# Regrouping the K=64 matmuls of the gated delta-rule chunk step by head parity, with key/query products and state products sharing PSUM tiles

A Trainium2 kernel in Tile, reviewed for correctness before it was run.

## The reference

~~~python
import numpy as np
import jax
import jax.numpy as jnp
def _softmax(x, axis=-1):
    return jax.nn.softmax(x, axis=axis)
def _gelu(x):
    return jax.nn.gelu(x, approximate=True)
def _silu(x):
    return jax.nn.silu(x)
def _sigmoid(x):
    return jax.nn.sigmoid(x)
def _layernorm(x, axis=-1, eps=1e-05):
    m = jnp.mean(x, axis=axis, keepdims=True)
    v = jnp.var(x, axis=axis, keepdims=True)
    return (x - m) / jnp.sqrt(v + eps)
def _scatter_add(tgt, idx, src, axis=0):
    return tgt.at[idx].add(src)
def _segment_sum(src, seg, n):
    return jax.ops.segment_sum(src, seg, n)
kernel_name = 'mk_seq_preln_d2_jaxref_r8_d94889'
def setup_inputs(seed: int=0):
    np.random.seed(seed)
    _w = jnp.asarray
    def _L0_attn_setup():
        import jax, jax.numpy as jnp
        import numpy as np
        B, T, D = (2, 512, 128)
        H, DK, DV, K = (16, 64, 128, 4)
        EPS = 1e-06
        def _causal_conv_silu(x, w):
            Kw = w.shape[1]
            xp = jnp.pad(x, ((0, 0), (Kw - 1, 0), (0, 0)))
            y = sum((w[:, j] * xp[:, j:j + x.shape[1], :] for j in range(Kw)))
            return jax.nn.silu(y)
        def _l2_norm(x, eps=EPS):
            n = jnp.sqrt(jnp.sum(x * x, axis=-1, keepdims=True))
            return x / jnp.maximum(n, eps)
        def _rms_norm(x, eps=EPS):
            x32 = x.astype(jnp.float32)
            ms = jnp.mean(x32 * x32, axis=-1, keepdims=True)
            return x32 * jax.lax.rsqrt(ms + eps)
        def _gdn_recurrence(q, k, v, alpha, beta):
            def step(S, inp):
                q_t, k_t, v_t, a_t, b_t = inp
                kS = jnp.einsum('bhd,bhdv->bhv', k_t, S)
                kkS = jnp.einsum('bhd,bhv->bhdv', k_t, kS)
                S = a_t[..., None, None] * (S - b_t[..., None, None] * kkS) + jnp.einsum('bhd,bhv->bhdv', k_t, v_t)
                o_t = jnp.einsum('bhdv,bhd->bhv', S, q_t)
                return (S, o_t)
            S0 = jnp.zeros((q.shape[0], H, DK, DV), dtype=jnp.float32)
            tm = lambda a: jnp.moveaxis(a, 1, 0)
            S, o = jax.lax.scan(step, S0, (tm(q), tm(k), tm(v), tm(alpha), tm(beta)))
            return (jnp.moveaxis(o, 0, 1), S)
        key = jax.random.key(seed)
        ks = jax.random.split(key, 13)
        s = lambda d: 1.0 / np.sqrt(d)
        inp = {'x': jax.random.normal(ks[0], (B, T, D), dtype=jnp.float32), 'Wq': jax.random.normal(ks[1], (H * DK, D), dtype=jnp.float32) * s(D), 'Wk': jax.random.normal(ks[2], (H * DK, D), dtype=jnp.float32) * s(D), 'Wv': jax.random.normal(ks[3], (H * DV, D), dtype=jnp.float32) * s(D), 'Wb': jax.random.normal(ks[4], (H, D), dtype=jnp.float32) * s(D), 'Wa': jax.random.normal(ks[5], (H, D), dtype=jnp.float32) * s(D), 'A_log': jax.random.normal(ks[6], (H,), dtype=jnp.float32) * 0.5, 'dt_bias': jax.random.normal(ks[7], (H,), dtype=jnp.float32) * 0.5, 'Wo': jax.random.normal(ks[8], (D, H * DV), dtype=jnp.float32) * s(H * DV), 'conv_q': jax.random.normal(ks[9], (H * DK, K), dtype=jnp.float32) * s(K), 'conv_k': jax.random.normal(ks[10], (H * DK, K), dtype=jnp.float32) * s(K), 'conv_v': jax.random.normal(ks[11], (H * DV, K), dtype=jnp.float32) * s(K)}
        return inp
    _L0_attn_in = _L0_attn_setup()
    def _L0_ffn_setup():
        import jax, jax.numpy as jnp
        import numpy as np
        key = jax.random.key(seed)
        kx, kw = jax.random.split(key)
        x = jax.random.normal(kx, (32, 512, 128), dtype=jnp.float32)
        weight = jax.random.normal(kw, (128, 128), dtype=jnp.float32) * 0.01
        return {'x': x, 'weight': weight}
    _L0_ffn_in = _L0_ffn_setup()
    def _L1_attn_setup():
        import jax, jax.numpy as jnp
        import numpy as np
        B, S, DIN, DIM = (1, 512, 128, 128)
        NH, NKV = (16, 4)
        HD = DIM // NH
        GS = NH // NKV
        key = jax.random.key(seed)
        ks = jax.random.split(key, 5)
        def w(k, shape, fan_in):
            return jax.random.normal(k, shape, jnp.float32) * fan_in ** (-0.5)
        return {'x': jax.random.normal(ks[0], (B, S, DIN), jnp.float32), 'wq': w(ks[1], (DIM, DIN), DIN), 'wk': w(ks[2], (NKV * HD, DIN), DIN), 'wv': w(ks[3], (NKV * HD, DIN), DIN), 'wo': w(ks[4], (DIM, DIM), DIM)}
    _L1_attn_in = _L1_attn_setup()
    def _L1_ffn_setup():
        import jax, jax.numpy as jnp
        import numpy as np
        B, L, D, E, K, DFF = (2, 256, 128, 8, 2, 512)
        key = jax.random.key(seed)
        kx, kr, kg, ku, kd = jax.random.split(key, 5)
        scale = 0.02
        return {'x': jax.random.normal(kx, (B, L, D), dtype=jnp.float32), 'Wr': jax.random.normal(kr, (E, D), dtype=jnp.float32) * scale, 'Wg': jax.random.normal(kg, (E, DFF, D), dtype=jnp.float32) * scale, 'Wu': jax.random.normal(ku, (E, DFF, D), dtype=jnp.float32) * scale, 'Wd': jax.random.normal(kd, (E, D, DFF), dtype=jnp.float32) * scale}
    _L1_ffn_in = _L1_ffn_setup()
    _d = {'L0_attn_x': _L0_attn_in['x'], 'L0_attn_Wq': _L0_attn_in['Wq'], 'L0_attn_Wk': _L0_attn_in['Wk'], 'L0_attn_Wv': _L0_attn_in['Wv'], 'L0_attn_Wb': _L0_attn_in['Wb'], 'L0_attn_Wa': _L0_attn_in['Wa'], 'L0_attn_A_log': _L0_attn_in['A_log'], 'L0_attn_dt_bias': _L0_attn_in['dt_bias'], 'L0_attn_Wo': _L0_attn_in['Wo'], 'L0_attn_conv_q': _L0_attn_in['conv_q'], 'L0_attn_conv_k': _L0_attn_in['conv_k'], 'L0_attn_conv_v': _L0_attn_in['conv_v'], 'L0_ffn_weight': _L0_ffn_in['weight'], 'L1_attn_wq': _L1_attn_in['wq'], 'L1_attn_wk': _L1_attn_in['wk'], 'L1_attn_wv': _L1_attn_in['wv'], 'L1_attn_wo': _L1_attn_in['wo'], 'L1_ffn_Wr': _L1_ffn_in['Wr'], 'L1_ffn_Wg': _L1_ffn_in['Wg'], 'L1_ffn_Wu': _L1_ffn_in['Wu'], 'L1_ffn_Wd': _L1_ffn_in['Wd']}
    _x0 = _d['L0_attn_x']
    _d['L0_attn_x'] = jax.random.normal(jax.random.fold_in(jax.random.key(seed), 1), (8, 256, 128), dtype=_x0.dtype)
    del _x0
    return _d
def reference(L0_attn_x, L0_attn_Wq, L0_attn_Wk, L0_attn_Wv, L0_attn_Wb, L0_attn_Wa, L0_attn_A_log, L0_attn_dt_bias, L0_attn_Wo, L0_attn_conv_q, L0_attn_conv_k, L0_attn_conv_v, L0_ffn_weight, L1_attn_wq, L1_attn_wk, L1_attn_wv, L1_attn_wo, L1_ffn_Wr, L1_ffn_Wg, L1_ffn_Wu, L1_ffn_Wd):
    def _L0_attn_ref(x, Wq, Wk, Wv, Wb, Wa, A_log, dt_bias, Wo, conv_q, conv_k, conv_v):
        import jax, jax.numpy as jnp
        import numpy as np
        B, T, D = (2, 512, 128)
        H, DK, DV, K = (16, 64, 128, 4)
        EPS = 1e-06
        def _causal_conv_silu(x, w):
            Kw = w.shape[1]
            xp = jnp.pad(x, ((0, 0), (Kw - 1, 0), (0, 0)))
            y = sum((w[:, j] * xp[:, j:j + x.shape[1], :] for j in range(Kw)))
            return jax.nn.silu(y)
        def _l2_norm(x, eps=EPS):
            n = jnp.sqrt(jnp.sum(x * x, axis=-1, keepdims=True))
            return x / jnp.maximum(n, eps)
        def _rms_norm(x, eps=EPS):
            x32 = x.astype(jnp.float32)
            ms = jnp.mean(x32 * x32, axis=-1, keepdims=True)
            return x32 * jax.lax.rsqrt(ms + eps)
        def _gdn_recurrence(q, k, v, alpha, beta):
            def step(S, inp):
                q_t, k_t, v_t, a_t, b_t = inp
                kS = jnp.einsum('bhd,bhdv->bhv', k_t, S)
                kkS = jnp.einsum('bhd,bhv->bhdv', k_t, kS)
                S = a_t[..., None, None] * (S - b_t[..., None, None] * kkS) + jnp.einsum('bhd,bhv->bhdv', k_t, v_t)
                o_t = jnp.einsum('bhdv,bhd->bhv', S, q_t)
                return (S, o_t)
            S0 = jnp.zeros((q.shape[0], H, DK, DV), dtype=jnp.float32)
            tm = lambda a: jnp.moveaxis(a, 1, 0)
            S, o = jax.lax.scan(step, S0, (tm(q), tm(k), tm(v), tm(alpha), tm(beta)))
            return (jnp.moveaxis(o, 0, 1), S)
        Bx, Tx = (x.shape[0], x.shape[1])
        q = _causal_conv_silu(x @ Wq.T, conv_q).reshape(Bx, Tx, H, DK)
        k = _causal_conv_silu(x @ Wk.T, conv_k).reshape(Bx, Tx, H, DK)
        v = _causal_conv_silu(x @ Wv.T, conv_v).reshape(Bx, Tx, H, DV)
        q = _l2_norm(q)
        k = _l2_norm(k)
        a_lin = (x @ Wa.T).astype(jnp.float32)
        alpha = jnp.exp(-jnp.exp(A_log) * jax.nn.softplus(a_lin + dt_bias))
        beta = 2.0 * jax.nn.sigmoid(x @ Wb.T)
        o, _S = _gdn_recurrence(q.astype(jnp.float32), k.astype(jnp.float32), v.astype(jnp.float32), alpha, beta)
        o = _rms_norm(o).astype(x.dtype).reshape(Bx, Tx, H * DV)
        return o @ Wo.T
    def _L0_ffn_ref(x, weight):
        import jax, jax.numpy as jnp
        import numpy as np
        b_weight = jnp.sign(weight)
        return jnp.einsum('bsi,oi->bso', x, b_weight)
    def _L1_attn_ref(x, wq, wk, wv, wo):
        import jax, jax.numpy as jnp
        import numpy as np
        B, S, DIN, DIM = (1, 512, 128, 128)
        NH, NKV = (16, 4)
        HD = DIM // NH
        GS = NH // NKV
        b, s, _ = x.shape
        q = (x @ wq.T).reshape(b, s, NKV, GS, HD)
        k = (x @ wk.T).reshape(b, s, NKV, HD)
        v = (x @ wv.T).reshape(b, s, NKV, HD)
        scale = jnp.asarray(HD ** 0.5, x.dtype)
        att = jnp.einsum('bsgmd,btgd->bgmst', q, k) / scale
        causal = jnp.triu(jnp.ones((s, s), bool), 1)
        att = jnp.where(causal, -jnp.inf, att)
        att = jax.nn.softmax(att, axis=-1)
        ctx = jnp.einsum('bgmst,btgd->bsgmd', att, v).reshape(b, s, DIM)
        return ctx @ wo.T
    def _L1_ffn_ref(x, Wr, Wg, Wu, Wd):
        import jax, jax.numpy as jnp
        import numpy as np
        B, L, D, E, K, DFF = (2, 256, 128, 8, 2, 512)
        Bb, Ll, Dd = x.shape
        T = Bb * Ll
        xt = x.reshape(T, Dd)
        logits = jnp.einsum('td,ed->te', xt, Wr)
        scores = jax.nn.softmax(logits, axis=-1)
        k_scores, k_ids = jax.lax.top_k(scores, K)
        eps = jnp.finfo(x.dtype).eps
        k_w = k_scores / (k_scores.sum(axis=-1, keepdims=True) + eps)
        combine = jnp.sum(jax.nn.one_hot(k_ids, E, dtype=x.dtype) * k_w[..., None], axis=1)
        g = jnp.einsum('td,efd->etf', xt, Wg)
        u = jnp.einsum('td,efd->etf', xt, Wu)
        h = jax.nn.relu(g) * u
        out_e = jnp.einsum('etf,edf->etd', h, Wd)
        out = jnp.einsum('te,etd->td', combine, out_e)
        return out.reshape(Bb, Ll, Dd)
    x = L0_attn_x
    x = x + _L0_attn_ref(_layernorm(x, axis=-1), L0_attn_Wq, L0_attn_Wk, L0_attn_Wv, L0_attn_Wb, L0_attn_Wa, L0_attn_A_log, L0_attn_dt_bias, L0_attn_Wo, L0_attn_conv_q, L0_attn_conv_k, L0_attn_conv_v)
    x = x + _L0_ffn_ref(_layernorm(x, axis=-1), L0_ffn_weight)
    x = x + _L1_attn_ref(_layernorm(x, axis=-1), L1_attn_wq, L1_attn_wk, L1_attn_wv, L1_attn_wo)
    x = x + _L1_ffn_ref(_layernorm(x, axis=-1), L1_ffn_Wr, L1_ffn_Wg, L1_ffn_Wu, L1_ffn_Wd)
    return x
~~~

## The kernel before

This version failed with a data race:

~~~text
PsumBankConflict: PSUM bank conflict (core 0): PE WRITE(kk0_0_0_0_430) and the earlier PE WRITE(kk0_0_0_0_430) both use PSUM bank 6, partitions 0-31, and nothing orders them: the earlier instruction is PE instruction #79 and engine PE is only synchronized with PE instructions through #74. PSUM collision: two Tensor Engine matmuls from different row tiles (stationary operands at SBUF partitions 0 and 64, tiling mode 64x128) write the same PSUM bank quadrant (partitions 0-127 and 0-127) without ordering. The PE array runs different row tiles of one tiling mode concurrently; on trn2 this is NRT error 1004 (PSUM_COLLISION) at 4 or more fp32 columns per matmul and silently wrong sums at 1-2 columns. Order the two with a semaphore wait, or put them on different banks. (neuron-cc's scheduler fences such pairs, in a pass concourse does not run; Tile serializes the accesses to each PSUM bank.)
Prior Instruction I-431 :  PE Matmult out=[dt.float32@kk0_0_0_0_430_set:[[512, 128], [1, 128]]] in=[dt.float32@kq0_0_250_set:[[2048, 64], [1, 128]], dt.float32@kq0_0_250_set:[[2048, 64], [1, 128]]] start_tensor_calc=True stop_tensor_calc=True tile_size=(64, 128) tile_position=(0, 0) 
Current Instruction I-432 :  PE Matmult out=[dt.float32@kk0_0_0_0_430_set+128:[[512, 128], [1, 128]]] in=[dt.float32@kq0_0_250_set+131072:[[2048, 64], [1, 128]], dt.float32@kq0_0_250_set+131072:[[2048, 64], [1, 128]]] start_tensor_calc=True stop_tensor_calc=True tile_size=(64, 128) tile_position=(64, 0) 
~~~

~~~python
from contextlib import ExitStack
import numpy as np
import concourse.bass as bass
import concourse.tile as tile
from concourse import mybir
from concourse._compat import with_exitstack
F32 = mybir.dt.float32
AF = mybir.ActivationFunctionType
ALU = mybir.AluOpType
AX = mybir.AxisListType
PSUM = bass.MemoryType.PSUM
P = 128
B, T, D = 8, 256, 128
NT = B * T // P
H, DK, DV, KW = 16, 64, 128, 4
HU = 8
NU = H // HU
NP = HU // 2
NKV, GS, HD = 4, 4, 8
E, DFF = 8, 512
NF = DFF // P
TG = 4
LEVELS = (1, 2, 4, 8, 16, 32, 64)
NEG = -1e30
C_ID, C_LE, C_GT, C_ONE, C_LVL = 0, 1, 2, 3, 4
C_CAUSAL = C_LVL + len(LEVELS)
C_SEL = C_CAUSAL + 2
N_CONST = C_SEL + 1
def constants():
    r = np.arange(P)
    row, col = r[:, None], r[None, :]
    c = np.zeros((P, N_CONST, P), np.float32)
    c[:, C_ID] = row == col
    c[:, C_LE] = row <= col
    c[:, C_GT] = row > col
    c[:, C_ONE] = 1.0
    for i, s in enumerate(LEVELS):
        c[:, C_LVL + i] = (row // (2 * s) == col // (2 * s)) & (row % (2 * s) < s) & (col % (2 * s) >= s)
    c[:, C_CAUSAL + 1] = np.where(col <= row, 0.0, NEG)
    sel = np.zeros((P, NP, HU), np.float32)
    for h in range(HU):
        sel[h % 2 * DK : (h % 2 + 1) * DK, h // 2, h] = 1.0
    c[:, C_SEL, : NP * HU] = sel.reshape(P, NP * HU)
    back = np.ascontiguousarray(sel.transpose(2, 1, 0))
    return c, back
@with_exitstack
def block_kernel(ctx: ExitStack, tc: tile.TileContext, a, out):
    nc = tc.nc
    mm = nc.tensor.matmul
    cp = ctx.enter_context(tc.tile_pool(name="const", bufs=1))
    x = cp.tile([P, NT, D], F32, name="x")
    x_in = a["x"].rearrange("(n p) d -> p n d", p=P)
    x_out = out.rearrange("(n p) d -> p n d", p=P)
    for q in range(4):
        nc.sync.dma_start(x[:, 4 * q : 4 * q + 4, :], x_in[:, 4 * q : 4 * q + 4, :])
    cst = cp.tile([P, N_CONST, P], F32, name="cst")
    nc.scalar.dma_start(cst, a["cst"])
    wab = cp.tile([P, 2 * H], F32, name="wab")
    nc.scalar.dma_start(wab, a["wab"])
    gate = cp.tile([P, 2, H], F32, name="gate")
    nc.scalar.dma_start(gate[:, 0, :], a["A_log"].partition_broadcast(P))
    nc.scalar.dma_start(gate[:, 1, :], a["dt_bias"].partition_broadcast(P))
    back = cp.tile([HU, NP, P], F32, name="back")
    nc.scalar.dma_start(back, a["back"])
    conv = cp.tile([P, 32, KW], F32, name="conv")
    nc.sync.dma_start(conv, a["conv"])
    def const(i):
        return cst[:, i, :]
    ident, le, gt, ones = const(C_ID), const(C_LE), const(C_GT), const(C_ONE)
    epsln = cp.tile([P, 1], F32, name="epsln")
    nc.gpsimd.memset(epsln, 1e-5)
    epsrms = cp.tile([P, 1], F32, name="epsrms")
    nc.gpsimd.memset(epsrms, 1e-6)
    def over_heads(m):
        return m.unsqueeze(1).to_broadcast([P, 4, P])
    def over_cols(v, n=P):
        return v.unsqueeze(2).to_broadcast([P, v.shape[1], n])
    def layernorm_T(t0, dst, sp, pp, tag):
        st = sp.tile([P, TG, 6], F32, tag="ln_st", name=f"st{tag}")
        mv = sp.tile([P, TG, 2], F32, tag="ln_mv", name=f"mv{tag}")
        rstd = sp.tile([P, TG], F32, tag="ln_rstd", name=f"rstd{tag}")
        xn = sp.tile([P, TG, D], F32, tag="ln_xn", name=f"xn{tag}")
        for j in range(TG):
            nc.vector.bn_stats(st[:, j, :], x[:, t0 + j, :])
            nc.vector.bn_aggr(mv[:, j, :], st[:, j, :])
        nc.scalar.activation(rstd, mv[:, :, 1], AF.Sqrt, bias=epsln)
        nc.vector.reciprocal(rstd, rstd)
        for j in range(TG):
            nc.vector.tensor_scalar(
                xn[:, j, :], x[:, t0 + j, :], mv[:, j, 0:1], rstd[:, j : j + 1], ALU.subtract, ALU.mult
            )
        ps = pp.tile([P, TG, P], F32, tag="ps", name=f"lnps{tag}")
        for j in range(TG):
            nc.tensor.transpose(ps[:, j, :], xn[:, j, :], ident)
        nc.scalar.copy(dst, ps.rearrange("p n t -> p (n t)"))
    with (
        tc.tile_pool(name="g_w", bufs=1) as wp,
        tc.tile_pool(name="g_s", bufs=2) as sp,
        tc.tile_pool(name="g_b", bufs=2) as bp,
        tc.tile_pool(name="g_g", bufs=2) as gp,
        tc.tile_pool(name="g_pa", bufs=2, space=PSUM) as pa,
        tc.tile_pool(name="g_pp", bufs=6, space=PSUM) as pp,
    ):
        w = wp.tile([P, 4096], F32, name="w")
        for q in range(4):
            nc.sync.dma_start(w[:, 1024 * q : 1024 * (q + 1)], a["wqkv"][:, 1024 * q : 1024 * (q + 1)])
        wo = wp.tile([P, H, D], F32, name="wo")
        nc.sync.dma_start(wo, a["wo"])
        xT = wp.tile([P, NT * P], F32, name="xT")
        for q in range(4):
            layernorm_T(4 * q, xT[:, 512 * q : 512 * (q + 1)], sp, pp, f"a{q}")
        la = wp.tile([P, NT, H], F32, name="la")
        nb = wp.tile([P, NT, H], F32, name="nb")
        pin = wp.tile([P, NT, H], F32, name="pin")
        dec = wp.tile([P, NT, H], F32, name="dec")
        nbp = wp.tile([P, NT, H], F32, name="nbp")
        ps = pp.tile([P, NT, 2 * H], F32, tag="ps", name="gateps")
        for t in range(NT):
            mm(ps[:, t, :], xT[:, t * P : (t + 1) * P], wab, start=True, stop=True)
        z = gp.tile([P, NT, H], F32, tag="rla", name="gate_z")
        e = gp.tile([P, NT, H], F32, tag="bd", name="gate_e")
        u = gp.tile([P, NT, H], F32, tag="at", name="gate_u")
        r = gp.tile([P, NT, H], F32, tag="f", name="gate_r")
        negA = wp.tile([P, H], F32, name="negA")
        def over_tiles(v):
            return v.unsqueeze(1).to_broadcast([P, NT, H])
        nc.vector.tensor_tensor(z, ps[:, :, 0:H], over_tiles(gate[:, 1, :]), ALU.add)
        nc.scalar.activation(nb, ps[:, :, H : 2 * H], AF.Exp, scale=-1.0)
        nc.vector.tensor_scalar(nb, nb, 1.0, None, ALU.add)
        nc.vector.reciprocal(nb, nb)
        nc.vector.tensor_scalar(nb, nb, -2.0, None, ALU.mult)
        nc.vector.scalar_tensor_tensor(e, z, -1.0, z, ALU.mult, ALU.min)
        nc.scalar.activation(e, e, AF.Exp)
        nc.scalar.activation(negA, gate[:, 0, :], AF.Exp)
        nc.vector.tensor_scalar(negA, negA, -1.0, None, ALU.mult)
        nc.vector.tensor_scalar(u, e, 1.0, None, ALU.add)
        nc.vector.scalar_tensor_tensor(e, u, -1.0, e, ALU.add, ALU.subtract)
        nc.vector.reciprocal(r, u)
        nc.vector.tensor_tensor(e, e, r, ALU.mult)
        nc.scalar.activation(u, u, AF.Ln)
        nc.vector.tensor_tensor(u, u, e, ALU.subtract)
        nc.vector.scalar_tensor_tensor(u, z, 0.0, u, ALU.max, ALU.add)
        nc.vector.tensor_tensor(la, u, over_tiles(negA), ALU.mult)
        ps = pp.tile([P, 2, NT, H], F32, tag="ps", name="prodps")
        mm(ps[:, 0], le, la, start=True, stop=True)
        mm(ps[:, 1], gt, la, start=True, stop=True)
        nc.scalar.activation(pin, ps[:, 0], AF.Exp)
        nc.scalar.activation(dec, ps[:, 1], AF.Exp)
        nc.vector.tensor_tensor(nbp, nb, pin, ALU.mult)
        def projected(b, i0, i1, dst, tag):
            ps = pa.tile([P, 2, T], F32, tag="pa", name=f"proj{tag}")
            y = sp.tile([P, 2, T], F32, tag="y", name=f"y{tag}", bufs=3)
            for j, i in enumerate((i0, i1)):
                mm(ps[:, j, :], w[:, i * P : (i + 1) * P], xT[:, b * T : (b + 1) * T], start=True, stop=True)
            for j, i in enumerate((i0, i1)):
                nc.scalar.activation(y[:, j, :], ps[:, j, :], AF.Copy, scale=conv[:, i, KW - 1 : KW])
                for s in range(1, KW):
                    nc.vector.scalar_tensor_tensor(
                        y[:, j, s:],
                        ps[:, j, : T - s],
                        conv[:, i, KW - 1 - s : KW - s],
                        y[:, j, s:],
                        ALU.mult,
                        ALU.add,
                    )
            nc.scalar.activation(dst, y, AF.Silu)
        def keys_values(b, n):
            tag = f"{b}_{n}"
            kq = bp.tile([P, NP, 2, T], F32, tag="kq", name=f"kq{tag}")
            vt = bp.tile([P, 2, HU, DV], F32, tag="vt", name=f"vt{tag}")
            kt = bp.tile([P, HU * DK], F32, tag="kt", name=f"kt{tag}")
            ssps = pp.tile([HU, 2 * T], F32, tag="ps", name=f"ss{tag}")
            for i in range(NP):
                projected(b, 8 + NP * n + i, NP * n + i, kq[:, i], f"{tag}_{i}")
                sq = sp.tile([P, 2 * T], F32, tag="sq", name=f"sq{tag}_{i}")
                nc.scalar.activation(sq, kq[:, i].rearrange("p s t -> p (s t)"), AF.Square)
                mm(ssps, const(C_SEL)[:, i * HU : (i + 1) * HU], sq, start=(i == 0), stop=(i == NP - 1))
            rn = sp.tile([HU, 2 * T], F32, tag="rn", name=f"rn{tag}")
            nc.vector.tensor_scalar(rn, ssps, 1e-12, None, ALU.max)
            for i in range(NP):
                vT = sp.tile([P, 2, T], F32, tag="vT", name=f"vT{tag}_{i}")
                h = HU * n + 2 * i
                projected(b, 16 + h, 17 + h, vT, f"v{tag}_{i}")
                ps = pa.tile([P, 2, 2, DV], F32, tag="pa", name=f"vps{tag}_{i}")
                for c in range(2):
                    for j in range(2):
                        nc.tensor.transpose(ps[:, c, j, :], vT[:, j, c * P : (c + 1) * P], ident)
                nc.scalar.copy(vt[:, :, 2 * i : 2 * i + 2, :], ps)
            nc.scalar.activation(rn, rn, AF.Sqrt)
            nc.vector.reciprocal(rn, rn)
            for i in range(NP):
                ps = pa.tile([P, 2 * T], F32, tag="pa", name=f"rb{tag}_{i}")
                mm(ps, back[:, i, :], rn, start=True, stop=True)
                f = kq[:, i].rearrange("p s t -> p (s t)")
                nc.vector.tensor_tensor(f, ps, f, ALU.mult)
            ps = pa.tile([P, NP, P], F32, tag="pa", name=f"kt{tag}")
            for i in range(NP):
                nc.tensor.transpose(ps[:, i, :], kq[:, i, 0, 0:P], ident)
            nc.scalar.copy(kt, ps.rearrange("p i d -> p (i d)"))
            return kq, vt, kt
        def group(b, c, n, g, kq, vt, kt, S, o, ss):
            t = 2 * b + c
            tag = f"{b}_{c}_{n}_{g}"
            cols = slice(c * P, (c + 1) * P)
            hs = slice(4 * g, 4 * g + 4)
            ha = slice(HU * n + 4 * g, HU * n + 4 * g + 4)
            def quad(mats, name, shape=(4, P)):
                ps = pp.tile([P, *shape], F32, tag="ps", name=f"{name}{tag}")
                for h in range(4):
                    dst, lhsT, rhs = mats(ps, h)
                    mm(dst, lhsT, rhs, start=True, stop=True)
                return ps
            def sb(name, bufs=None):
                kw = {} if bufs is None else {"bufs": bufs}
                return gp.tile([P, 4, P], F32, tag=name, name=f"{name}{tag}", **kw)
            def rows(h):
                return slice(DK * (h % 2), DK * (h % 2 + 1))
            def k_of(h):
                return kq[rows(h), 2 * g + h // 2, 0, cols]
            def q_of(h):
                return kq[rows(h), 2 * g + h // 2, 1, cols]
            rla = sb("rla")
            nc.gpsimd.tensor_tensor(rla, over_heads(le), over_cols(la[:, t, ha]), ALU.mult)
            gps = pp.tile([P, 4, P], F32, tag="ps", name=f"G{tag}")
            mm(gps, gt, rla, start=True, stop=True)
            dm = sb("dm")
            nc.scalar.activation(dm, gps, AF.Exp)
            nc.gpsimd.tensor_tensor(dm, dm, over_heads(le), ALU.mult)
            kk = quad(lambda ps, h: (ps[:, h, :], k_of(h), k_of(h)), "kk")
            nlt = sb("nlt")
            nc.vector.tensor_tensor(nlt, kk, dm, ALU.mult)
            bd = sb("bd")
            nc.gpsimd.tensor_tensor(bd, over_heads(ident), over_cols(nb[:, t, ha]), ALU.mult)
            bps = pp.tile([P, 4, P], F32, tag="ps", name=f"bT{tag}")
            mm(bps, ones, bd, start=True, stop=True)
            nc.vector.tensor_tensor(nlt, bps, nlt, ALU.mult)
            qk = quad(lambda ps, h: (ps[:, h, :], k_of(h), q_of(h)), "qk")
            at = sb("at")
            nc.vector.tensor_tensor(at, qk, dm, ALU.mult)
            mt = sb("mt", 3)
            nc.gpsimd.tensor_tensor(mt, nlt, over_heads(const(C_LVL)), ALU.mult)
            nc.gpsimd.tensor_tensor(mt, mt, over_heads(ident), ALU.add)
            tps = pp.tile([P, 4, P], F32, tag="ps", name=f"m0{tag}")
            for h in range(4):
                nc.tensor.transpose(tps[:, h, :], mt[:, h, :], ident)
            m = sb("m", 3)
            nc.scalar.copy(m, tps)
            for lv in range(1, len(LEVELS)):
                ls = sb("ls", 3)
                nc.gpsimd.tensor_tensor(ls, nlt, over_heads(const(C_LVL + lv)), ALU.mult)
                xps = quad(lambda ps, h: (ps[:, h, :], ls[:, h, :], m[:, h, :]), f"X{lv}")
                f = sb("f")
                nc.vector.tensor_tensor(f, xps, over_heads(ident), ALU.add)
                tps = quad(lambda ps, h: (ps[:, h, :], f[:, h, :], mt[:, h, :]), f"Mt{lv}")
                mt2 = sb("mt", 3)
                if lv + 1 < len(LEVELS):
                    mps = quad(lambda ps, h: (ps[:, h, :], mt[:, h, :], f[:, h, :]), f"M{lv}")
                    m = sb("m", 3)
                    nc.scalar.copy(m, mps)
                    nc.vector.tensor_copy(mt2, tps)
                else:
                    nc.scalar.copy(mt2, tps)
                mt = mt2
            def s_of(h):
                return S[rows(h), 2 * g + h // 2, :]
            if c == 0:
                v = vt[:, c, hs, :]
            else:
                ks = quad(lambda ps, h: (ps[:, h, :], k_of(h), s_of(h)), "KS")
                v = sb("v")
                nc.vector.tensor_tensor(v, ks, over_cols(nbp[:, t, ha]), ALU.mult)
                nc.gpsimd.tensor_tensor(v, v, vt[:, c, hs, :], ALU.add)
            wps = quad(lambda ps, h: (ps[:, h, :], mt[:, h, :], v[:, h, :]), "W")
            ws = sb("ws")
            nc.scalar.copy(ws, wps)
            if c == 0:
                wd = sb("wd")
                nc.vector.tensor_tensor(wd, wps, over_cols(dec[:, t, ha]), ALU.mult)
                sps = quad(
                    lambda ps, h: (
                        ps[rows(h), h // 2, :],
                        kt[:, (4 * g + h) * DK : (4 * g + h + 1) * DK],
                        wd[:, h, :],
                    ),
                    "S",
                    (2, P),
                )
                nc.scalar.copy(S[:, 2 * g : 2 * g + 2, :], sps)
            ops = quad(lambda ps, h: (ps[:, h, :], at[:, h, :], ws[:, h, :]), "O")
            if c == 0:
                nc.vector.tensor_copy(o[:, hs, :], ops)
            else:
                qs = quad(lambda ps, h: (ps[:, h, :], q_of(h), s_of(h)), "QS")
                nc.vector.tensor_tensor(o[:, hs, :], qs, over_cols(pin[:, t, ha]), ALU.mult)
                nc.vector.tensor_tensor(o[:, hs, :], ops, o[:, hs, :], ALU.add)
            sq = sb("osq")
            nc.scalar.activation(sq, o[:, hs, :], AF.Square)
            nc.vector.tensor_reduce(ss[:, hs], sq, AX.X, ALU.add)
        def out_proj(b, n, o, ss):
            nc.scalar.activation(ss, ss, AF.Sqrt, scale=1.0 / DV, bias=epsrms)
            nc.vector.reciprocal(ss, ss)
            for c in range(2):
                t = 2 * b + c
                yps = pp.tile([P, D], F32, tag="ps", name=f"yps{t}_{n}")
                for g in range(HU // 4):
                    hs = slice(4 * g, 4 * g + 4)
                    nc.gpsimd.tensor_tensor(o[:, c, hs, :], o[:, c, hs, :], over_cols(ss[:, c, hs]), ALU.mult)
                    ps = pp.tile([P, 4, P], F32, tag="ps", name=f"oTps{t}_{n}_{g}")
                    for h in range(4):
                        nc.tensor.transpose(ps[:, h, :], o[:, c, 4 * g + h, :], ident)
                    oT = gp.tile([P, 4, P], F32, tag="oT", name=f"oT{t}_{n}_{g}")
                    nc.vector.tensor_copy(oT, ps)
                    for h in range(4):
                        hh = 4 * g + h
                        mm(yps, oT[:, h, :], wo[:, HU * n + hh, :], start=(hh == 0), stop=(hh == HU - 1))
                nc.vector.tensor_tensor(x[:, t, :], yps, x[:, t, :], ALU.add)
        for b in range(B):
            for n in range(NU):
                kq, vt, kt = keys_values(b, n)
                S = bp.tile([P, NP, DV], F32, tag="S", name=f"S{b}_{n}")
                o = bp.tile([P, 2, HU, DV], F32, tag="o", name=f"o{b}_{n}")
                ss = bp.tile([P, 2, HU], F32, tag="oss", name=f"oss{b}_{n}")
                for c in range(2):
                    for g in range(HU // 4):
                        group(b, c, n, g, kq, vt, kt, S, o[:, c], ss[:, c])
                out_proj(b, n, o, ss)
    with (
        tc.tile_pool(name="t_w", bufs=1) as wp,
        tc.tile_pool(name="t_s", bufs=2) as sp,
        tc.tile_pool(name="t_pp", bufs=4, space=PSUM) as pp,
        tc.tile_pool(name="t_p2", bufs=2, space=PSUM) as p2,
    ):
        wf = wp.tile([P, D], F32, name="wf")
        nc.sync.dma_start(wf, a["wf"])
        wq = wp.tile([P, GS, P], F32, name="wq")
        nc.sync.dma_start(wq, a["wq1"])
        wk = wp.tile([P, P], F32, name="wk")
        nc.sync.dma_start(wk, a["wk1"])
        wv = wp.tile([P, NKV * HD], F32, name="wv")
        nc.sync.dma_start(wv, a["wv1"])
        wo1 = wp.tile([P, D], F32, name="wo1")
        nc.sync.dma_start(wo1, a["wo1"])
        wr = wp.tile([P, E], F32, name="wr")
        nc.sync.dma_start(wr, a["wr"])
        rank = wp.tile([P, E], F32, name="rank")
        nc.sync.dma_start(rank, a["rank"])
        wg = wp.tile([P, E, DFF], F32, name="wg")
        wu = wp.tile([P, E, DFF], F32, name="wu")
        wd = wp.tile([P, E, NF, D], F32, name="wd")
        for q in range(0, E, 2):
            nc.sync.dma_start(wg[:, q : q + 2], a["wg"][:, q : q + 2])
            nc.sync.dma_start(wu[:, q : q + 2], a["wu"][:, q : q + 2])
            nc.sync.dma_start(wd[:, q : q + 2], a["wd"][:, q : q + 2])
        sgn = wp.tile([P, D], F32, name="sgn")
        neg = wp.tile([P, D], F32, name="neg")
        nc.vector.tensor_scalar(sgn, wf, 0.0, None, ALU.is_gt)
        nc.vector.tensor_scalar(neg, wf, 0.0, None, ALU.is_lt)
        nc.vector.tensor_tensor(sgn, sgn, neg, ALU.subtract)
        causal = cst[:, C_CAUSAL : C_CAUSAL + 2, :].rearrange("p c t -> p (c t)")
        def add_projection(q, lhsT, rhs, name):
            ps = pp.tile([P, TG, D], F32, tag="ps", name=f"{name}{q}")
            for j in range(TG):
                mm(ps[:, j, :], lhsT[:, j * P : (j + 1) * P], rhs, start=True, stop=True)
            nc.vector.tensor_tensor(x[:, 4 * q : 4 * q + 4, :], ps, x[:, 4 * q : 4 * q + 4, :], ALU.add)
        def sign_layer(q):
            xT = sp.tile([P, TG * P], F32, tag="xT", name=f"xTf{q}")
            layernorm_T(4 * q, xT, sp, pp, f"f{q}")
            add_projection(q, xT, sgn, "sl")
        def attention(q):
            xT = sp.tile([P, TG * P], F32, tag="xT", name=f"xTa{q}")
            layernorm_T(4 * q, xT, sp, pp, f"t{q}")
            qT = sp.tile([P, GS, TG * P], F32, tag="qT", name=f"qT{q}")
            kT = sp.tile([P, TG * P], F32, tag="kT", name=f"kT{q}")
            for m in range(GS):
                ps = pp.tile([P, TG * P], F32, tag="ps", name=f"q1_{q}_{m}")
                mm(ps, wq[:, m, :], xT, start=True, stop=True)
                nc.scalar.copy(qT[:, m, :], ps)
            ps = pp.tile([P, TG * P], F32, tag="ps", name=f"k1_{q}")
            mm(ps, wk, xT, start=True, stop=True)
            nc.scalar.copy(kT, ps)
            va = sp.tile([P, TG, NKV, HD + 1], F32, tag="va", name=f"va{q}")
            nc.gpsimd.memset(va[:, :, :, HD : HD + 1], 1.0)
            ps = pp.tile([P, TG, NKV, HD], F32, tag="ps", name=f"v1_{q}")
            for j in range(TG):
                mm(ps[:, j], xT[:, j * P : (j + 1) * P], wv, start=True, stop=True)
            nc.vector.tensor_copy(va[:, :, :, 0:HD], ps)
            cT = sp.tile([P, TG * P], F32, tag="cT", name=f"cT{q}")
            for j in range(TG):
                nk = j % 2 + 1
                k0 = (j - j % 2) * P
                cx = sp.tile([P, NKV, GS, HD], F32, tag="cx", name=f"cx{q}_{j}")
                for g in range(NKV):
                    tag = f"{q}_{j}_{g}"
                    rows = slice(32 * g, 32 * g + HD)
                    ps = p2.tile([P, GS, 2 * P], F32, tag="sc", name=f"sc{tag}")
                    sc = sp.tile([P, GS, 2 * P], F32, tag="scs", name=f"scs{tag}")
                    for m in range(GS):
                        mm(
                            ps[:, m, : nk * P],
                            qT[rows, m, j * P : (j + 1) * P],
                            kT[rows, k0 : k0 + nk * P],
                            start=True,
                            stop=True,
                        )
                    s = sc[:, :, : nk * P]
                    mask = causal[:, (2 - nk) * P :]
                    nc.vector.tensor_tensor(
                        s, ps[:, :, : nk * P], mask.unsqueeze(1).to_broadcast([P, GS, nk * P]), ALU.add
                    )
                    mx = sp.tile([P, GS], F32, tag="mx", name=f"mx{tag}")
                    nc.vector.tensor_reduce(mx, s, AX.X, ALU.max)
                    nc.vector.tensor_tensor(s, s, over_cols(mx, nk * P), ALU.subtract)
                    nc.scalar.activation(s, s, AF.Exp, scale=HD**-0.5)
                    aT = sp.tile([P, 2, GS, P], F32, tag="aT", name=f"aT{tag}")
                    for kc in range(nk):
                        tp = pp.tile([P, GS, P], F32, tag="ps", name=f"tp{tag}_{kc}")
                        for m in range(GS):
                            nc.tensor.transpose(tp[:, m, :], sc[:, m, kc * P : (kc + 1) * P], ident)
                        nc.scalar.copy(aT[:, kc], tp)
                    av = pp.tile([P, GS, HD + 1], F32, tag="ps", name=f"av{tag}")
                    for m in range(GS):
                        for kc in range(nk):
                            mm(
                                av[:, m, :],
                                aT[:, kc, m, :],
                                va[:, j - j % 2 + kc, g, :],
                                start=(kc == 0),
                                stop=(kc == nk - 1),
                            )
                    rd = sp.tile([P, GS], F32, tag="rd", name=f"rd{tag}")
                    nc.vector.reciprocal(rd, av[:, :, HD])
                    nc.vector.tensor_tensor(cx[:, g], av[:, :, 0:HD], over_cols(rd, HD), ALU.mult)
                tp = pp.tile([P, P], F32, tag="ps", name=f"cTp{q}_{j}")
                nc.tensor.transpose(tp, cx.rearrange("p g m d -> p (g m d)"), ident)
                nc.scalar.copy(cT[:, j * P : (j + 1) * P], tp)
            add_projection(q, cT, wo1, "ao")
        def experts(q):
            xT = sp.tile([P, TG * P], F32, tag="xT", name=f"xTe{q}")
            layernorm_T(4 * q, xT, sp, pp, f"e{q}")
            ps = pp.tile([P, TG, E], F32, tag="ps", name=f"lg{q}")
            for j in range(TG):
                mm(ps[:, j], xT[:, j * P : (j + 1) * P], wr, start=True, stop=True)
            def small(name):
                return sp.tile([P, TG, E], F32, tag=name, name=f"{name}{q}")
            def one(name):
                return sp.tile([P, TG], F32, tag=name, name=f"{name}{q}")
            sc, rest, hit, cand = small("r_sc"), small("r_rest"), small("r_hit"), small("r_cand")
            cw = small("r_cw")
            mx, den, top = one("r_mx"), one("r_den"), one("r_top")
            nc.vector.tensor_reduce(mx, ps, AX.X, ALU.max)
            nc.vector.tensor_tensor(sc, ps, over_cols(mx, E), ALU.subtract)
            nc.scalar.activation(sc, sc, AF.Exp)
            nc.vector.tensor_reduce(den, sc, AX.X, ALU.add)
            nc.vector.reciprocal(den, den)
            nc.vector.tensor_tensor(sc, sc, over_cols(den, E), ALU.mult)
            ranks = rank.unsqueeze(1).to_broadcast([P, TG, E])
            def first_max(src, dst):
                nc.vector.tensor_reduce(top, src, AX.X, ALU.max)
                nc.vector.tensor_tensor(cand, src, over_cols(top, E), ALU.is_equal)
                nc.vector.tensor_tensor(cand, cand, ranks, ALU.mult)
                nc.vector.tensor_reduce(top, cand, AX.X, ALU.max)
                nc.vector.tensor_tensor(dst, cand, over_cols(top, E), ALU.is_equal)
            first_max(sc, hit)
            nc.vector.scalar_tensor_tensor(rest, hit, -2.0, sc, ALU.mult, ALU.add)
            first_max(rest, cw)
            nc.vector.tensor_tensor(cw, cw, hit, ALU.add)
            nc.vector.tensor_tensor(cw, cw, sc, ALU.mult)
            nc.vector.tensor_reduce(den, cw, AX.X, ALU.add)
            nc.vector.tensor_scalar(den, den, float(np.finfo(np.float32).eps), None, ALU.add)
            nc.vector.reciprocal(den, den)
            nc.vector.tensor_tensor(cw, cw, over_cols(den, E), ALU.mult)
            for e in range(E):
                hT = sp.tile([P, NF, TG * P], F32, tag="hT", name=f"hT{q}_{e}")
                for f in range(NF):
                    fs = slice(f * P, (f + 1) * P)
                    gps = pp.tile([P, TG * P], F32, tag="ps", name=f"g{q}_{e}_{f}")
                    mm(gps, wg[:, e, fs], xT, start=True, stop=True)
                    ups = pp.tile([P, TG * P], F32, tag="ps", name=f"u{q}_{e}_{f}")
                    mm(ups, wu[:, e, fs], xT, start=True, stop=True)
                    gs = sp.tile([P, TG * P], F32, tag="gs", name=f"gs{q}_{e}_{f}")
                    nc.scalar.activation(gs, gps, AF.Relu)
                    nc.vector.tensor_tensor(hT[:, f, :], ups, gs, ALU.mult)
                ops = p2.tile([P, TG, D], F32, tag="sc", name=f"o{q}_{e}")
                for j in range(TG):
                    for f in range(NF):
                        mm(
                            ops[:, j, :],
                            hT[:, f, j * P : (j + 1) * P],
                            wd[:, e, f, :],
                            start=(f == 0),
                            stop=(f == NF - 1),
                        )
                for j in range(TG):
                    xt = x[:, 4 * q + j, :]
                    nc.vector.scalar_tensor_tensor(xt, ops[:, j, :], cw[:, j, e : e + 1], xt, ALU.mult, ALU.add)
            nc.sync.dma_start(x_out[:, 4 * q : 4 * q + 4, :], x[:, 4 * q : 4 * q + 4, :])
        for q in range(NT // TG):
            sign_layer(q)
            attention(q)
        for q in range(NT // TG):
            experts(q)
def kernel(**inputs):
    import concourse.bacc as bacc
    from concourse.bass_utils import run_bass_kernel_spmd
    i = {k: np.asarray(v) for k, v in inputs.items()}
    def t(m):
        return np.swapaxes(m, -1, -2)
    wq1 = np.zeros((D, GS, NKV, 32), np.float32)
    wq1[..., :HD] = t(i["L1_attn_wq"]).reshape(D, NKV, GS, HD).transpose(0, 2, 1, 3)
    wk1 = np.zeros((D, NKV, 32), np.float32)
    wk1[..., :HD] = t(i["L1_attn_wk"]).reshape(D, NKV, HD)
    cst, back = constants()
    arrays = {
        "x": i["L0_attn_x"].reshape(B * T, D),
        "cst": cst,
        "back": back,
        "wab": np.concatenate([t(i["L0_attn_Wa"]), t(i["L0_attn_Wb"])], axis=1),
        "A_log": i["L0_attn_A_log"],
        "dt_bias": i["L0_attn_dt_bias"],
        "conv": np.concatenate([i["L0_attn_conv_q"], i["L0_attn_conv_k"], i["L0_attn_conv_v"]])
        .reshape(32, P, KW)
        .transpose(1, 0, 2),
        "wqkv": np.concatenate([t(i["L0_attn_Wq"]), t(i["L0_attn_Wk"]), t(i["L0_attn_Wv"])], axis=1),
        "wo": t(i["L0_attn_Wo"]).reshape(H, DV, D).transpose(1, 0, 2),
        "wf": t(i["L0_ffn_weight"]),
        "wq1": wq1.reshape(D, GS, P),
        "wk1": wk1.reshape(D, P),
        "wv1": t(i["L1_attn_wv"]),
        "wo1": t(i["L1_attn_wo"]),
        "wr": t(i["L1_ffn_Wr"]),
        "rank": np.tile(np.arange(E, 0, -1, dtype=np.float32), (P, 1)),
        "wg": t(i["L1_ffn_Wg"]).transpose(1, 0, 2),
        "wu": t(i["L1_ffn_Wu"]).transpose(1, 0, 2),
        "wd": t(i["L1_ffn_Wd"]).reshape(E, NF, P, D).transpose(2, 0, 1, 3),
    }
    arrays = {f"in_{k}": np.ascontiguousarray(v) for k, v in arrays.items()}
    nc = bacc.Bacc("TRN2", target_bir_lowering=False, num_devices=1)
    aps = {
        k[3:]: nc.dram_tensor(k, v.shape, mybir.dt.from_np(v.dtype), kind="ExternalInput").ap()
        for k, v in arrays.items()
    }
    out = nc.dram_tensor("out_x", (B * T, D), F32, kind="ExternalOutput").ap()
    with tile.TileContext(nc) as tc:
        block_kernel(tc, aps, out)
    r = run_bass_kernel_spmd(nc, [arrays], core_ids=[0])
    return r.results[0]["out_x"].reshape(B, T, D)
~~~

## The change

Heads sit two to a 128-partition block, so a head's 64-deep products use either the lower or the upper row half of the PE array. The change collects the even heads and the odd heads of each group of four into separate one-bank PSUM tiles, so that each bank is written from one row half only. One matmul now streams keys and queries together to give both `k·k` and `k·q`. The products of keys and of queries with the carried state share a tile in the same way, and VectorE writes the results back into head order through strided views.

~~~diff
--- before.py
+++ after.py
@@ -214,8 +214,10 @@
                 kw = {} if bufs is None else {"bufs": bufs}
                 return gp.tile([P, 4, P], F32, tag=name, name=f"{name}{tag}", **kw)
             def rows(h):
                 return slice(DK * (h % 2), DK * (h % 2 + 1))
+            def half(m, par):
+                return m.rearrange("p (i j) t -> p j i t", j=2)[:, par]
             def k_of(h):
                 return kq[rows(h), 2 * g + h // 2, 0, cols]
             def q_of(h):
                 return kq[rows(h), 2 * g + h // 2, 1, cols]
@@ -225,19 +227,20 @@
             mm(gps, gt, rla, start=True, stop=True)
             dm = sb("dm")
             nc.scalar.activation(dm, gps, AF.Exp)
             nc.gpsimd.tensor_tensor(dm, dm, over_heads(le), ALU.mult)
-            kk = quad(lambda ps, h: (ps[:, h, :], k_of(h), k_of(h)), "kk")
-            nlt = sb("nlt")
-            nc.vector.tensor_tensor(nlt, kk, dm, ALU.mult)
+            nlt, at = sb("nlt"), sb("at")
+            for par in range(2):
+                ps = pp.tile([P, 2, 2, P], F32, tag="ps", name=f"kq{tag}_{par}")
+                for i in range(2):
+                    mm(ps[:, i], k_of(2 * i + par), kq[rows(par), 2 * g + i, :, cols], start=True, stop=True)
+                nc.vector.tensor_tensor(half(nlt, par), ps[:, :, 0, :], half(dm, par), ALU.mult)
+                nc.vector.tensor_tensor(half(at, par), ps[:, :, 1, :], half(dm, par), ALU.mult)
             bd = sb("bd")
             nc.gpsimd.tensor_tensor(bd, over_heads(ident), over_cols(nb[:, t, ha]), ALU.mult)
             bps = pp.tile([P, 4, P], F32, tag="ps", name=f"bT{tag}")
             mm(bps, ones, bd, start=True, stop=True)
             nc.vector.tensor_tensor(nlt, bps, nlt, ALU.mult)
-            qk = quad(lambda ps, h: (ps[:, h, :], k_of(h), q_of(h)), "qk")
-            at = sb("at")
-            nc.vector.tensor_tensor(at, qk, dm, ALU.mult)
             mt = sb("mt", 3)
             nc.gpsimd.tensor_tensor(mt, nlt, over_heads(const(C_LVL)), ALU.mult)
             nc.gpsimd.tensor_tensor(mt, mt, over_heads(ident), ALU.add)
             tps = pp.tile([P, 4, P], F32, tag="ps", name=f"m0{tag}")
@@ -265,11 +268,18 @@
                 return S[rows(h), 2 * g + h // 2, :]
             if c == 0:
                 v = vt[:, c, hs, :]
             else:
-                ks = quad(lambda ps, h: (ps[:, h, :], k_of(h), s_of(h)), "KS")
                 v = sb("v")
-                nc.vector.tensor_tensor(v, ks, over_cols(nbp[:, t, ha]), ALU.mult)
+                for par in range(2):
+                    ps = pp.tile([P, 2, 2, P], F32, tag="ps", name=f"S1{tag}_{par}")
+                    for i in range(2):
+                        h = 2 * i + par
+                        mm(ps[:, 0, i, :], k_of(h), s_of(h), start=True, stop=True)
+                        mm(ps[:, 1, i, :], q_of(h), s_of(h), start=True, stop=True)
+                    ht = slice(ha.start + par, ha.stop, 2)
+                    nc.vector.tensor_tensor(half(v, par), ps[:, 0], over_cols(nbp[:, t, ht]), ALU.mult)
+                    nc.vector.tensor_tensor(half(o[:, hs, :], par), ps[:, 1], over_cols(pin[:, t, ht]), ALU.mult)
                 nc.gpsimd.tensor_tensor(v, v, vt[:, c, hs, :], ALU.add)
             wps = quad(lambda ps, h: (ps[:, h, :], mt[:, h, :], v[:, h, :]), "W")
             ws = sb("ws")
             nc.scalar.copy(ws, wps)
@@ -289,10 +299,8 @@
             ops = quad(lambda ps, h: (ps[:, h, :], at[:, h, :], ws[:, h, :]), "O")
             if c == 0:
                 nc.vector.tensor_copy(o[:, hs, :], ops)
             else:
-                qs = quad(lambda ps, h: (ps[:, h, :], q_of(h), s_of(h)), "QS")
-                nc.vector.tensor_tensor(o[:, hs, :], qs, over_cols(pin[:, t, ha]), ALU.mult)
                 nc.vector.tensor_tensor(o[:, hs, :], ops, o[:, hs, :], ALU.add)
             sq = sb("osq")
             nc.scalar.activation(sq, o[:, hs, :], AF.Square)
             nc.vector.tensor_reduce(ss[:, hs], sq, AX.X, ALU.add)
~~~

## The check

The check is the build for the chip, then a run in the instruction-level simulator with its race detector on. The run must end, and the outputs must be finite and agree with the reference within bounds. The ways it can end:

A. it passes
B. a data race: two accesses to the same memory (SBUF, PSUM or DRAM) that nothing orders, a PSUM bank conflict among them
C. a semaphore race: a wait that different increments can meet, or an increment or clear that is not ordered with a wait and can change what the wait sees
D. deadlock or hang: instructions wait on each other for ever, whether the build finds the cycle, the simulator stops, or the run times out
E. NaN or inf turns up in an output or on the way
F. wrong values: finite, but they differ from the reference by more than the check allows
G. a read of memory that was never written or still holds another tile's data, or an access out of bounds
H. the build refuses the kernel: no space, an operand or instruction that the hardware rules do not allow, or a check of the builder such as low-precision accumulation
I. the chip stops the program with an error

## The review, before the run

**Row tiles against PSUM banks (the earlier failure).** Every remaining matmul with fewer than 128 contraction rows needs a look.
- New `kq` tile: for a fixed `par`, `k_of(2 * i + par)` and `kq[rows(par), 2 * g + i, :, cols]` both start at partition 64·par. Both matmuls into the bank use one row tile. The tile is 2·2·128 = 512 fp32, exactly one bank, and each output is 256 columns.
- New `S1` tile: four matmuls, all with `h = 2 * i + par`, so `rows(h)` is constant. It is also one bank.
- `"S"` quad: contraction 128, outputs at `ps[rows(h), h // 2, :]`. These are column tiles on disjoint quadrants, which the Trainium skill's PSUM page allows in one bank.
- `rb`: eight rows, always at partition 0, one matmul per tile.
- Layer-1 scores: `rows = slice(32 * g, 32 * g + HD)`, with one `g` per `sc` tile, so one row tile per bank pair.
- A slot changes row tile only after its VectorE readers finish. They waited for the last matmul, so PE's wait on them orders old and new writes.

**PE write against VectorE read in one bank.** In `S1`, `ps[:, 0]` could be read while the last `q_of` matmul still writes `ps[:, 1]`. All four matmuls precede both reads in code, and Tile serializes same-bank pairs within a tensor. The same holds for `kq`. ScalarE and VectorE both reading `wps` follows the pattern of `gateps`, which precedes the old failing instruction.

**Slots.** PSUM is 2 + 6 banks in the first phase and 4 + 2·2 in the second. No tag was added. `nlt` and `at` keep two buffers and are first written in code order. At most `yps` plus one transpose tile stay live together in `out_proj`, so no cycle over slots appears.

**Indices.** `half` maps (i, j) of four heads to fixed j, giving heads par and par + 2, which matches the matmul's `2 * i + par`. `ht = slice(ha.start + par, ha.stop, 2)` gives two heads: for `ha` = 12..16 and par = 1 these are 13 and 15. Operand shapes are all [128, 2, 128], with one PSUM input per instruction.

**Initialisation.** `nlt`, `at` and `v` get both halves before any whole read. At `c == 1`, `o[:, hs, :]` is fully written by the two `par` passes before `ops` is added. `S` is filled for both `g` at `c == 0`.

**Algebra.**
- `dm[s,t]` = Γt/Γs for s ≤ t. `nlt` becomes −Lᵀ after the `bps` product.
- Each level computes M − M·L·M, in both orientations except at the last, which forms only the transposed `mt2`.
- `v` = v − βΓ(k·S), and `o` = Γ(q·S) + `at`ᵀw. Both match the recurrence, in which v is not scaled by beta.
- `dec` carries the state to the second chunk.

**Second phase, not vouched for by the earlier run.** The causal mask slice for `nk` = 1 takes the triangular half. Softmax subtracts the masked row maximum. Accumulation groups in `av` and `ops` run one after another in their banks. The top-2 choice picks the first maximum by rank. Expert outputs are small beside the residual, so a near-tie flip would hardly show.

**Finite values.** `la` ≤ 0, so exponentials only underflow. The mask is −1e30, not −inf. The denominators are bounded away from zero.

**Least trust.** The new views deserve the least trust: the stepped slice `ht` with an odd start, where the count must round up to 2, and `half` applied to the sliced `o`. A wrong count would show at build as a shape mismatch. Ordinary slicing semantics give 2. The next weakest point is any PSUM ordering after the first group that the earlier run never reached; the walk above found none open.

Chances: A 83%, B 5%, C 1%, D 1%, E 1%, F 4%, G 1%, H 3%, I 1%.

Forecast: A.

## The result

The version passed the check.

## Why

**One row tile per bank.** The earlier run decides what was wrong. I-431 and I-432 wrote tile `kk0_0_0_0_430` from stationary operands at SBUF partitions 0 and 64, and the engine was "only synchronized with PE instructions through #74". Four quads had that shape: `kk`, `qk`, `KS` and `QS`. In each, `rows(h)` alternates with `h` inside one bank.

The change removes all four. In the new `kq` tile, `mm(ps[:, i], k_of(2 * i + par), kq[rows(par), 2 * g + i, :, cols], start=True, stop=True)` has a fixed `par`, so both matmuls start at partition 64·par. In `S1`, `h = 2 * i + par` does the same for four matmuls. Both tiles are 2·2·128 = 512 fp32, one bank each, and each pass of `par` takes its own, so the two parities never share a tile. Writing both parities into one bank with nothing ordering them would bring the reported conflict back.

**A slot that changes row half.** The slots of tag `ps` rotate, so a bank used by the upper half may later serve the lower. PE's write to the new tile waits for the old tile's VectorE reads, and those reads waited for the old matmuls. The older matmuls are therefore complete.

**Reads beside writes in `S1`.** The matmuls go k, q, k, q. The read of `ps[:, 0]` needs only the first and third by its bytes, while the fourth writes `ps[:, 1]` in the same bank. What orders them is tracking by bank, with all four matmuls ahead of the read in code. In `kq` the bytes suffice: each matmul writes both the key and the query columns, so the first read needs both. Reading inside the `i` loop would change this argument.

**Start flags.** Several `start=True` groups share a bank. Each is a single matmul, so clearing the written-bits of the bank harms no partial sum, and the data stays.

**Layout.** `half` maps four heads to (i, j) and fixes j, so `par` selects heads par and par + 2, the same heads the matmuls used. Writing "(j i)" instead would have put heads 0 and 2 in places 0 and 1: finite and wrong. `kq` holds keys at index 0 and queries at 1, because `projected(b, 8 + NP * n + i, NP * n + i, kq[:, i], f"{tag}_{i}")` names the key block first. Hence `ps[:, :, 0, :]` feeds `nlt` and `ps[:, :, 1, :]` feeds `at`. `ht` steps by 2 from `ha.start + par`, giving exactly two gate columns.

**Initialisation.** Both passes of `par` complete `nlt`, `at`, `v` and, at `c == 1`, `o[:, hs, :]` before any whole read. The add of `ops` follows.

**Not settled.** The earlier run stopped at `kk`, so it does not show that `qk`, `KS` and `QS` would each have been reported. Their operands alternate between the row halves in the same way, so a report was to be expected. No version with only some of the four regrouped is shown (not run). The error margin and the running time are not shown either.

## On a chip

The Trainium skill's "ScalarE: Activation LUTs" says that the results of ScalarE's table-based functions, here `Exp`, `Silu`, `Sqrt` and `Ln`, are not fp32-exact. The pass leaves open whether the ordering holds under real timing. The tool message says that the removed collision is NRT error 1004 on trn2; no chip run of this version is shown.

## The review in hindsight

The review was right, and the deciding step was going through every matmul with fewer than 128 contraction rows, instead of only the one the tool had named. The words "for a fixed `par`" and "so `rows(h)` is constant" close the old failure at both new tiles, and the line on slots that change row tile closes reuse.

One support was taken too broadly. The review rests `S1` on "Tile serializes same-bank pairs within a tensor". The printed failure shows a same-bank pair within one tensor, both on PE, with nothing ordering it. The pass is consistent with the statement for PE against VectorE, which is how the review used it, but the exception deserved a sentence.

"The same holds for `kq`" is right, and `kq` needs less: there each matmul writes columns that the first VectorE read takes, so the data dependence alone is enough.

The fear about `ht` and `half` was reasonable, and both were worked out before the forecast: `ht` with numbers (13 and 15), `half` as heads par and par + 2.

## What to carry to other kernels

When matmuls contract over fewer than 128 rows, list the start partition of the stationary operand for every matmul that writes a given PSUM bank quadrant, and among those of one tiling mode keep one row tile per bank quadrant or check that a wait or an explicit drain orders writes from different row tiles. Disjoint columns do not help, and the run before this change shows that program order on PE did not count as ordering for such a pair. After a fix, apply the same list to every sibling product, since a race report may name only one pair, as this one did. When results are regrouped, check that the view that writes them back selects the same heads as the matmul indices.
